# A change to a kernel

A Trainium2 kernel in Tile for eight cores. Each change is traced through the code before it is run; then its result is given, and at the end why.

## The inputs

From the reference program:

~~~python
kernel_name = 'mk_pixart_seq_d1_seqx_r4_5fe24f'
~~~

The reference program's inputs, by name, type and shape, before any split over the cores:

~~~text
x: bfloat16 [16, 256, 256]
cond_1024: bfloat16 [16, 256]
ctx_1024: bfloat16 [16, 256, 256]
L0_xcond_W_mod: bfloat16 [256, 1536]
L0_xcond_b_mod: bfloat16 [1536]
L0_xcond_W_qkv: bfloat16 [256, 768]
L0_xcond_b_qkv: bfloat16 [768]
L0_xcond_W_proj: bfloat16 [256, 256]
L0_xcond_b_proj: bfloat16 [256]
L0_xcond_W_qc: bfloat16 [256, 256]
L0_xcond_b_qc: bfloat16 [256]
L0_xcond_W_kvc: bfloat16 [256, 512]
L0_xcond_b_kvc: bfloat16 [512]
L0_xcond_W_cproj: bfloat16 [256, 256]
L0_xcond_b_cproj: bfloat16 [256]
L0_xcond_W_mlp1: bfloat16 [256, 1024]
L0_xcond_b_mlp1: bfloat16 [1024]
L0_xcond_W_mlp2: bfloat16 [1024, 256]
L0_xcond_b_mlp2: bfloat16 [256]
~~~

## The kernel

This version passes the check below.

~~~python
from concourse import mybir
from concourse.libnrt import PhysicalAddress
from concourse.masks import make_identity
from concourse.replica_groups import get_dma_mask_from_physical, logical_to_physical_core_id
ACT = mybir.ActivationFunctionType
ALU = mybir.AluOpType
BF = mybir.dt.bfloat16
F32 = mybir.dt.float32
EPS = 1e-6
W8 = ("core_a", "core_b", "hbm")
def input_shard_spec():
    return {
        "x": (W8, None, None),
        "cond_1024": (W8, None),
        "ctx_1024": (W8, None, None),
    }
def kernel(tc, ins, outs):
    nc = tc.nc
    out = outs[0]
    g = lambda n: ins["L0_xcond_" + n]
    with (
        tc.sbuf_pool(name="w", bufs=1) as wp,
        tc.psum_pool(name="ps", bufs=2) as pS,
        tc.psum_pool(name="pm", bufs=4) as pM,
    ):
        sb = lambda shape, dt, name: wp.tile(shape, dt, name=name)
        misc = lambda name, dt=F32: pM.tile([128, 512], dt, name=name, tag="M")
        xt = [sb([128, 2, 256], BF, f"x{b}") for b in range(2)]
        ct = [sb([128, 2, 256], BF, f"c{b}") for b in range(2)]
        rows = sb([32, 128], BF, "rows")
        brow = sb([1, 5, 256], BF, "brow")
        bgate = sb([1, 2, 256], BF, "bgate")
        wmod = sb([128, 2, 1536], BF, "wmod")
        wqkv = sb([128, 2, 768], BF, "wqkv")
        wproj = sb([128, 2, 256], BF, "wproj")
        wqc = sb([128, 2, 256], BF, "wqc")
        wkvc = sb([128, 2, 512], BF, "wkvc")
        wcproj = sb([128, 2, 256], BF, "wcproj")
        wm1 = sb([128, 2, 1024], BF, "wm1")
        wm2 = sb([128, 8, 256], BF, "wm2")
        kc = lambda w: w.rearrange("(k p) n -> p k n", p=128)
        tok = lambda t, b: t[b].rearrange("(p j) d -> p j d", j=2)
        vec = lambda v, lo, n: v[lo * 128:(lo + n) * 128].rearrange("(c p) -> c p", p=128)
        row = lambda v, lo: v[lo:lo + 256].unsqueeze(0)
        nc.scalar.preload_act_table_set("natural_log_exp_and_others")
        nc.sync.dma_start(out=xt[0][:], in_=tok(ins["x"], 0))
        nc.scalar.dma_start(out=rows[28:32, :], in_=ins["cond_1024"].rearrange("b (k p) -> (b k) p", p=128))
        nc.sync.dma_start(out=wmod[:, :, 0:512], in_=kc(g("W_mod"))[:, :, 0:512])
        nc.scalar.dma_start(out=rows[0:12, :], in_=vec(g("b_mod"), 0, 12))
        nc.gpsimd.dma_start(out=rows[12:16, :], in_=vec(g("b_qkv"), 0, 4))
        nc.gpsimd.dma_start(out=rows[16:18, :], in_=vec(g("b_qc"), 0, 2))
        nc.gpsimd.dma_start(out=rows[18:20, :], in_=vec(g("b_kvc"), 0, 2))
        nc.gpsimd.dma_start(out=rows[20:28, :], in_=vec(g("b_mlp1"), 0, 8))
        nc.sync.dma_start(out=wqkv[:], in_=kc(g("W_qkv")))
        nc.sync.dma_start(out=xt[1][:], in_=tok(ins["x"], 1))
        nc.scalar.dma_start(out=ct[0][:], in_=tok(ins["ctx_1024"], 0))
        nc.sync.dma_start(out=wkvc[:], in_=kc(g("W_kvc")))
        nc.sync.dma_start(out=wmod[:, :, 512:768], in_=kc(g("W_mod"))[:, :, 512:768])
        nc.sync.dma_start(out=wproj[:], in_=kc(g("W_proj")))
        for i, (nm, lo) in enumerate([("b_qkv", 512), ("b_proj", 0), ("b_kvc", 256), ("b_cproj", 0), ("b_mlp2", 0)]):
            nc.gpsimd.dma_start(out=brow[:, i, :], in_=row(g(nm), lo))
        nc.gpsimd.dma_start(out=bgate[:, 0, :], in_=row(g("b_mod"), 512))
        nc.gpsimd.dma_start(out=bgate[:, 1, :], in_=row(g("b_mod"), 1280))
        nc.sync.dma_start(out=wqc[:], in_=kc(g("W_qc")))
        nc.sync.dma_start(out=ct[1][:], in_=tok(ins["ctx_1024"], 1))
        nc.sync.dma_start(out=wcproj[:], in_=kc(g("W_cproj")))
        nc.sync.dma_start(out=wmod[:, :, 768:1536], in_=kc(g("W_mod"))[:, :, 768:1536])
        nc.sync.dma_start(out=wm1[:], in_=kc(g("W_mlp1")))
        nc.sync.dma_start(out=wm2[:], in_=kc(g("W_mlp2")))
        ident = sb([128, 128], BF, "ident")
        make_identity(nc, ident[:])
        ones = sb([1, 256], BF, "ones")
        nc.vector.memset(ones[:], 1.0)
        mhalf = sb([128, 2], F32, "mhalf")
        nc.vector.memset(mhalf[:], -0.5)
        epsb = sb([128, 1], F32, "epsb")
        nc.vector.memset(epsb[:], EPS)
        par = sb([128, 2], F32, "par")
        pm = misc("par_ps")
        nc.vector.memset(par[:], 0.0)
        idr = ident[:].rearrange("p (a e s) -> p a e s", e=2, s=16)
        for e in range(2):
            nc.vector.tensor_reduce(par[:, e:e + 1], idr[:, :, e, :], axis=mybir.AxisListType.XY, op=ALU.add)
        vaug = {}
        for b in range(2):
            for a in "sc":
                vaug[a, b] = sb([128, 2, 16, 17], BF, f"vaug{a}{b}")
                nc.gpsimd.memset(vaug[a, b][:, :, :, 16:17], 1.0)
        def stats(src, name, on_pool):
            st = sb([128, 2, 6], F32, name + "st")
            mv = sb([128, 2, 2], F32, name + "mv")
            rs = sb([128, 2], F32, name + "rs")
            for j in range(2):
                nc.vector.bn_stats(st[:, j, :], src[:, j, :])
                nc.vector.bn_aggr(mv[:, j, :], st[:, j, :])
            if on_pool:
                ve = sb([128, 2], F32, name + "ve")
                nc.vector.tensor_scalar(ve[:], mv[:, :, 1], EPS, None, ALU.add)
                nc.gpsimd.tensor_tensor(rs[:], ve[:], mhalf[:], ALU.pow)
            else:
                lv = sb([128, 2], F32, name + "lv")
                nc.scalar.activation(lv[:], mv[:, :, 1], ACT.Ln, bias=epsb[:])
                nc.scalar.activation(rs[:], lv[:], ACT.Exp, scale=-0.5)
            return mv, rs
        def norm_T(src, name, on_pool, scale=None, shift=None, eng=None):
            eng = eng or nc.vector
            mv, rs = stats(src, name, on_pool)
            xn = sb([128, 2, 256], BF, name + "xn")
            for j in range(2):
                nc.vector.tensor_scalar(xn[:, j, :], src[:, j, :], mv[:, j, 0:1], rs[:, j:j + 1], ALU.subtract, ALU.mult)
            xT = sb([128, 2, 256], BF, name + "xT")
            tp = misc(name + "tp", BF)
            tpv = tp[:].rearrange("p (c t) -> p c t", c=2)
            for c in range(2):
                for j in range(2):
                    nc.tensor.transpose(tpv[:, c, j * 128:(j + 1) * 128], xn[:, j, c * 128:(c + 1) * 128], ident[:])
            if scale is None:
                nc.vector.tensor_copy(xT[:], tpv)
            else:
                for c in range(2):
                    nc.vector.tensor_scalar(xT[:, c, :], tpv[:, c, :], scale(c), shift(c), ALU.mult, ALU.add)
            return xT
        def chan_proj(w, lo, xT, name):
            ps = misc(name)
            psv = ps[:].rearrange("p (m t) -> p m t", m=2)
            for m in range(2):
                for k in range(2):
                    nc.tensor.matmul(psv[:, m, :], lhsT=w[:, k, lo + m * 128: lo + (m + 1) * 128], rhs=xT[:, k, :], start=k == 0, stop=k == 1)
            return psv
        def tok_proj(w, lo, xT, bias, name, nk=2):
            ps = misc(name)
            psv = ps[:].rearrange("p (j d) -> p j d", j=2)
            for j in range(2):
                for k in range(nk):
                    nc.tensor.matmul(psv[:, j, :], lhsT=xT[:, k, j * 128:(j + 1) * 128], rhs=w[:, k, lo:lo + 256], start=k == 0, stop=False)
                nc.tensor.matmul(psv[:, j, :], lhsT=ones[:, 0:128], rhs=bias, start=False, stop=True)
            return psv
        def q_evac(psv, bcol, name):
            q = sb([128, 2, 256], BF, name)
            for m in range(2):
                nc.vector.tensor_scalar(q[:, m, :], psv[:, m, :], bcol(m), None, ALU.add)
            return q
        def k_evac(psv, bcol, name):
            k = sb([128, 2, 2, 256], BF, name)
            for m in range(2):
                for e in range(2):
                    nc.vector.tensor_scalar(k[:, m, e, :], psv[:, m, :], bcol(m), par[:, e:e + 1], ALU.add, ALU.mult)
            return k
        def v_evac(psv, va):
            nc.vector.tensor_copy(va[:, :, :, 0:16], psv.rearrange("p j (h d) -> p j h d", d=16))
        def attention(q, k, va, name):
            pv = [misc(f"{name}pv{t}") for t in range(2)]
            for c in range(2):
                for e in range(2):
                    for gp in range(2):
                        S = pS.tile([128, 2, 2, 256], F32, name=f"{name}S", tag="S")
                        for kk in range(2):
                            for u in range(2):
                                r = 32 * (2 * gp + u)
                                nc.tensor.matmul(S[:, u, kk, :], lhsT=k[r:r + 32, c, e, kk * 128:(kk + 1) * 128], rhs=q[r:r + 32, c, :], start=True, stop=True, tile_position=(r, 0))
                        P = wp.tile([128, 2, 2, 256], BF, name=f"{name}P", tag="P", bufs=8)
                        nc.scalar.activation(P[:], S[:], ACT.Exp, scale=0.25)
                        for u in range(2):
                            h = c * 8 + (2 * gp + u) * 2 + e
                            for t in range(2):
                                for kk in range(2):
                                    nc.tensor.matmul(pv[t][:, h * 17:h * 17 + 17], lhsT=P[:, u, kk, t * 128:(t + 1) * 128], rhs=va[:, kk, h, :], start=kk == 0, stop=kk == 1)
            o = sb([128, 2, 256], BF, name + "o")
            oT = sb([128, 2, 256], BF, name + "oT")
            tp = misc(name + "tp", BF)
            tpv = tp[:].rearrange("p (c t) -> p c t", c=2)
            for t in range(2):
                pvv = pv[t][:, 0:272].rearrange("p (h d) -> p h d", d=17)
                rec = sb([128, 16], F32, f"{name}rec{t}")
                nc.vector.reciprocal(rec[:], pvv[:, :, 16])
                nc.vector.tensor_tensor(o[:, t, :].rearrange("p (h d) -> p h d", d=16), pvv[:, :, 0:16], rec[:].unsqueeze(2).to_broadcast([128, 16, 16]), ALU.mult)
                for c in range(2):
                    nc.tensor.transpose(tpv[:, c, t * 128:(t + 1) * 128], o[:, t, c * 128:(c + 1) * 128], ident[:])
            nc.vector.tensor_copy(oT[:], tpv)
            return oT
        cols_ps = misc("cols_ps", BF)
        nc.tensor.transpose(cols_ps[:, 0:32], rows[:], ident[0:32, 0:32])
        cols = sb([128, 32], F32, "cols")
        nc.vector.tensor_copy(cols[:], cols_ps[:, 0:32])
        col = lambda i: cols[:, i:i + 1]
        cl = sb([128, 4], F32, "cl")
        ce = sb([128, 4], F32, "ce")
        sl = sb([128, 2, 2], BF, "sl")
        nc.vector.tensor_scalar(cl[:], cols[:, 28:32], -80.0, None, ALU.max)
        nc.scalar.activation(ce[:], cl[:], ACT.Exp, scale=-1.0)
        nc.vector.tensor_scalar(ce[:], ce[:], 1.0, None, ALU.add)
        nc.vector.reciprocal(ce[:], ce[:])
        nc.vector.tensor_tensor(sl[:].rearrange("p b k -> p (b k)"), ce[:], cols[:, 28:32], ALU.mult)
        mod = sb([128, 8, 2], F32, "mod")
        def mod_cols(i0, src0, name):
            ps = misc(name)
            for i in range(4):
                for k in range(2):
                    nc.tensor.matmul(ps[:, 2 * i:2 * i + 2], lhsT=wmod[:, k, (src0 + i) * 128:(src0 + i + 1) * 128], rhs=sl[:, :, k], start=k == 0, stop=k == 1)
            for i in range(4):
                nc.vector.tensor_scalar(mod[:, i0 + i, :], ps[:, 2 * i:2 * i + 2], col(src0 + i), 1.0 if i >= 2 else 0.0, ALU.add, ALU.add)
        sbc = sb([128, 2, 2, 128], BF, "sbc")
        def gate_bc(lo, bi, b, name):
            ps = misc(name)
            for k in range(2):
                nc.tensor.matmul(ps[:, 0:256], lhsT=sbc[:, b, k, :], rhs=wmod[:, k, lo:lo + 256], start=k == 0, stop=False)
            nc.tensor.matmul(ps[:, 0:256], lhsT=ones[:, 0:128], rhs=bgate[:, bi, :], start=False, stop=True)
            gt = sb([128, 256], BF, name + "s")
            nc.vector.tensor_copy(gt[:], ps[:, 0:256])
            return gt
        wpg, bpg, wm2g, bm2g = [], [], [], []
        def gate_a():
            for b in range(2):
                ga = gate_bc(512, 0, b, f"ga{b}")
                w = sb([128, 2, 256], BF, f"wpg{b}")
                for k in range(2):
                    nc.gpsimd.tensor_tensor(w[:, k, :], wproj[:, k, :], ga[:], ALU.mult)
                br = sb([1, 256], BF, f"bpg{b}")
                nc.gpsimd.tensor_tensor(br[:], brow[:, 1, :], ga[0:1, :], ALU.mult)
                wpg.append(w)
                bpg.append(br)
        def gate_m():
            for b in range(2):
                gm = gate_bc(1280, 1, b, f"gm{b}")
                w = sb([128, 8, 256], BF, f"wm2g{b}")
                for k in range(8):
                    nc.gpsimd.tensor_tensor(w[:, k, :], wm2[:, k, :], gm[:], ALU.mult)
                br = sb([1, 256], BF, f"bm2g{b}")
                nc.gpsimd.tensor_tensor(br[:], brow[:, 4, :], gm[0:1, :], ALU.mult)
                wm2g.append(w)
                bm2g.append(br)
        def self_prep(b):
            n = f"s{b}"
            xT = norm_T(xt[b], n, False, lambda c: mod[:, 2 + c, b:b + 1], lambda c: mod[:, c, b:b + 1])
            qp = chan_proj(wqkv, 0, xT, n + "qp")
            q = q_evac(qp, lambda m: col(12 + m), n + "q")
            kp = chan_proj(wqkv, 256, xT, n + "kp")
            k = k_evac(kp, lambda m: col(14 + m), n + "k")
            vp = tok_proj(wqkv, 512, xT, brow[:, 0, :], n + "vp")
            v_evac(vp, vaug["s", b])
            return q, k
        def ctx_prep(b):
            n = f"t{b}"
            cT = norm_T(ct[b], n, True)
            kp = chan_proj(wkvc, 0, cT, n + "kp")
            k = k_evac(kp, lambda m: col(18 + m), n + "k")
            vp = tok_proj(wkvc, 256, cT, brow[:, 2, :], n + "vp")
            v_evac(vp, vaug["c", b])
            return k
        def post_self(b, oT):
            n = f"u{b}"
            pp = tok_proj(wpg[b], 0, oT, bpg[b][:], n + "pp")
            x1 = sb([128, 2, 256], F32, n + "x1")
            nc.vector.tensor_tensor(x1[:], pp, xt[b][:], ALU.add)
            xT = norm_T(x1, n, True)
            qp = chan_proj(wqc, 0, xT, n + "qp")
            q = q_evac(qp, lambda m: col(16 + m), n + "q")
            return x1, q
        def post_cross(b, oT, x1):
            n = f"v{b}"
            pp = tok_proj(wcproj, 0, oT, brow[:, 3, :], n + "pp")
            x2 = sb([128, 2, 256], F32, n + "x2")
            nc.vector.tensor_tensor(x2[:], pp, x1[:], ALU.add)
            xT = norm_T(x2, n, True, lambda c: mod[:, 6 + c, b:b + 1], lambda c: mod[:, 4 + c, b:b + 1])
            return x2, xT
        def mlp(b, x2, xT, y):
            n = f"m{b}"
            hT = sb([128, 8, 256], BF, n + "h")
            for i in range(4):
                hp = chan_proj(wm1, 256 * i, xT, f"{n}hp{i}")
                for m in range(2):
                    nc.scalar.activation(hT[:, 2 * i + m, :], hp[:, m, :], ACT.Gelu_apprx_tanh, bias=col(20 + 2 * i + m))
            yp = tok_proj(wm2g[b], 0, hT, bm2g[b][:], n + "yp", nk=8)
            nc.vector.tensor_tensor(y, yp, x2[:], ALU.add)
        mod_cols(0, 0, "modA")
        q0, k0 = self_prep(0)
        oT0 = attention(q0, k0, vaug["s", 0], "as0")
        q1, k1 = self_prep(1)
        nc.vector.tensor_copy(sbc[:], sl[:].unsqueeze(3).to_broadcast([128, 2, 2, 128]))
        gate_a()
        oT1 = attention(q1, k1, vaug["s", 1], "as1")
        kc0 = ctx_prep(0)
        x10, qc0 = post_self(0, oT0)
        cT0 = attention(qc0, kc0, vaug["c", 0], "ac0")
        kc1 = ctx_prep(1)
        x11, qc1 = post_self(1, oT1)
        mod_cols(4, 6, "modM")
        gate_m()
        cT1 = attention(qc1, kc1, vaug["c", 1], "ac1")
        y = sb([128, 2, 2, 256], BF, "y")
        x20, mT0 = post_cross(0, cT0, x10)
        mlp(0, x20, mT0, y[:, 0])
        x21, mT1 = post_cross(1, cT1, x11)
        mlp(1, x21, mT1, y[:, 1])
        every = sb([128, 8, 1024], BF, "every")
        ov = out.rearrange("(r b) (p j) d -> p r b (j d)", r=8, p=128)
        ev = every[:].rearrange("p r (b f) -> p r b f", b=2)
        mine = y[:].rearrange("p b j d -> p (b j d)")
        with tc.collective(replica_groups=[list(range(8))], shared_outs=[every[:]], sems=7) as cc:
            for arm in tc.SwitchCoreId([mybir.EngineType.Pool, mybir.EngineType.SP]):
                r = arm.logical % 8
                phys = lambda i: PhysicalAddress.from_phys(logical_to_physical_core_id(arm.logical - r + i, arm.node_id_4))
                if r == 0:
                    cc.wait_entry_barrier(synchronizes=[])
                    nc.sync.dma_start(out=ov[:, 0], in_=y[:].rearrange("p b j d -> p b (j d)"))
                    for s in range(1, 8):
                        mask = get_dma_mask_from_physical(phys(s).phys, arm.pa.phys)
                        cc.wait_inc(cc.sems[s - 1], bin(mask).count("1"), acquire=[every[:, s]])
                        nc.sync.dma_start(out=ov[:, s], in_=ev[:, s])
                else:
                    dst = phys(0)
                    mask = get_dma_mask_from_physical(arm.pa.phys, dst.phys)
                    cc.remote_dma(every[:, r], mine, remote_sem=cc.sems[r - 1], pid=dst.pnc, routing_id=dst.rid, dma_engine_mask=mask)
~~~

## The check

Each version is built for the chip and then run in the instruction-level simulator with its race detector on. The run must end, and the outputs must be finite and agree with the reference within bounds. A version can fail by a data race, a semaphore race, a deadlock, NaN or inf, wrong values, a read of memory that it has not written, or a refusal by the build. The simulator fills memory that was never written with NaN and refuses most reads of bytes that still belong to an earlier tile. Tile gives a tile its slot at its first write; tiles of one tag take their slots in the order in which the code first writes them, while other ready work may be reordered; a deadlock over slots is found when the kernel is built. The race detector takes semaphore waits and drains, with what follows from them, as order. Queue order serves between TensorE's matmuls and transposes, except in the row-tile case below; on another engine it does not order a compute instruction's write after an earlier compute instruction's read, whatever the distance. It also counts as data races, when nothing orders them, two engines on one PSUM bank and 32-partition quadrant, reads included; two matmuls from different row tiles of one tiling mode into one bank and quadrant; and two Pool instructions in which different Q7 cores both read or both write the same 16 partitions, the cores being counted from each operand's start partition. A wait on an engine's compute instruction covers its earlier compute instructions. Most reads of SBUF or PSUM bytes last written under another tensor's name are refused, padding included.

## Change 1, to the kernel above

~~~diff
--- before.py
+++ after.py
@@ -4,9 +4,11 @@
 from concourse.replica_groups import get_dma_mask_from_physical, logical_to_physical_core_id
 ACT = mybir.ActivationFunctionType
 ALU = mybir.AluOpType
+AX = mybir.AxisListType
 BF = mybir.dt.bfloat16
 F32 = mybir.dt.float32
 EPS = 1e-6
+SAFE = 57600.0
 W8 = ("core_a", "core_b", "hbm")
 def input_shard_spec():
     return {
@@ -21,14 +23,22 @@
     with (
         tc.sbuf_pool(name="w", bufs=1) as wp,
         tc.psum_pool(name="ps", bufs=2) as pS,
-        tc.psum_pool(name="pm", bufs=4) as pM,
+        tc.psum_pool(name="pv", bufs=1) as pV,
+        tc.psum_pool(name="pm", bufs=1) as pM,
     ):
         sb = lambda shape, dt, name: wp.tile(shape, dt, name=name)
-        misc = lambda name, dt=F32: pM.tile([128, 512], dt, name=name, tag="M")
+        mbank = pM.tile([128, 2, 256], F32, name="mbank")
+        turn = [0]
+        def half(name):
+            turn[0] ^= 1
+            return mbank[:, turn[0], :]
+        halfb = lambda name: half(name).bitcast(BF)
+        big = lambda name: pS.tile([128, 3, 2, 256], F32, name=name, tag="S")
         xt = [sb([128, 2, 256], BF, f"x{b}") for b in range(2)]
         ct = [sb([128, 2, 256], BF, f"c{b}") for b in range(2)]
-        rows = sb([32, 128], BF, "rows")
-        brow = sb([1, 5, 256], BF, "brow")
+        rowsA = sb([22, 128], BF, "rowsA")
+        rowsB = sb([14, 128], BF, "rowsB")
+        brow = sb([1, 3, 256], BF, "brow")
         bgate = sb([1, 2, 256], BF, "bgate")
         wmod = sb([128, 2, 1536], BF, "wmod")
         wqkv = sb([128, 2, 768], BF, "wqkv")
@@ -40,58 +50,60 @@
         wm2 = sb([128, 8, 256], BF, "wm2")
         kc = lambda w: w.rearrange("(k p) n -> p k n", p=128)
         tok = lambda t, b: t[b].rearrange("(p j) d -> p j d", j=2)
-        vec = lambda v, lo, n: v[lo * 128:(lo + n) * 128].rearrange("(c p) -> c p", p=128)
+        vec = lambda v: v.rearrange("(c p) -> c p", p=128)
         row = lambda v, lo: v[lo:lo + 256].unsqueeze(0)
+        nc.sync.dma_start(out=xt[0][:], in_=tok(ins["x"], 0))
+        nc.scalar.dma_start(out=rowsA[0:4, :], in_=ins["cond_1024"].rearrange("b (k p) -> (b k) p", p=128))
         nc.scalar.preload_act_table_set("natural_log_exp_and_others")
-        nc.sync.dma_start(out=xt[0][:], in_=tok(ins["x"], 0))
-        nc.scalar.dma_start(out=rows[28:32, :], in_=ins["cond_1024"].rearrange("b (k p) -> (b k) p", p=128))
         nc.sync.dma_start(out=wmod[:, :, 0:512], in_=kc(g("W_mod"))[:, :, 0:512])
-        nc.scalar.dma_start(out=rows[0:12, :], in_=vec(g("b_mod"), 0, 12))
-        nc.gpsimd.dma_start(out=rows[12:16, :], in_=vec(g("b_qkv"), 0, 4))
-        nc.gpsimd.dma_start(out=rows[16:18, :], in_=vec(g("b_qc"), 0, 2))
-        nc.gpsimd.dma_start(out=rows[18:20, :], in_=vec(g("b_kvc"), 0, 2))
-        nc.gpsimd.dma_start(out=rows[20:28, :], in_=vec(g("b_mlp1"), 0, 8))
+        nc.scalar.dma_start(out=rowsA[4:16, :], in_=vec(g("b_mod")))
+        nc.scalar.dma_start(out=rowsA[16:22, :], in_=vec(g("b_qkv")))
         nc.sync.dma_start(out=wqkv[:], in_=kc(g("W_qkv")))
         nc.sync.dma_start(out=xt[1][:], in_=tok(ins["x"], 1))
-        nc.scalar.dma_start(out=ct[0][:], in_=tok(ins["ctx_1024"], 0))
-        nc.sync.dma_start(out=wkvc[:], in_=kc(g("W_kvc")))
+        nc.sync.dma_start(out=ct[0][:], in_=tok(ins["ctx_1024"], 0))
         nc.sync.dma_start(out=wmod[:, :, 512:768], in_=kc(g("W_mod"))[:, :, 512:768])
         nc.sync.dma_start(out=wproj[:], in_=kc(g("W_proj")))
-        for i, (nm, lo) in enumerate([("b_qkv", 512), ("b_proj", 0), ("b_kvc", 256), ("b_cproj", 0), ("b_mlp2", 0)]):
-            nc.gpsimd.dma_start(out=brow[:, i, :], in_=row(g(nm), lo))
-        nc.gpsimd.dma_start(out=bgate[:, 0, :], in_=row(g("b_mod"), 512))
-        nc.gpsimd.dma_start(out=bgate[:, 1, :], in_=row(g("b_mod"), 1280))
+        nc.sync.dma_start(out=wkvc[:], in_=kc(g("W_kvc")))
+        nc.sync.dma_start(out=ct[1][:], in_=tok(ins["ctx_1024"], 1))
         nc.sync.dma_start(out=wqc[:], in_=kc(g("W_qc")))
-        nc.sync.dma_start(out=ct[1][:], in_=tok(ins["ctx_1024"], 1))
         nc.sync.dma_start(out=wcproj[:], in_=kc(g("W_cproj")))
         nc.sync.dma_start(out=wmod[:, :, 768:1536], in_=kc(g("W_mod"))[:, :, 768:1536])
         nc.sync.dma_start(out=wm1[:], in_=kc(g("W_mlp1")))
         nc.sync.dma_start(out=wm2[:], in_=kc(g("W_mlp2")))
         ident = sb([128, 128], BF, "ident")
         make_identity(nc, ident[:])
+        nc.gpsimd.dma_start(out=bgate[:, 0, :], in_=row(g("b_mod"), 512))
+        nc.gpsimd.dma_start(out=brow[:, 0, :], in_=row(g("b_proj"), 0))
+        nc.gpsimd.dma_start(out=rowsB[0:2, :], in_=vec(g("b_qc")))
+        nc.gpsimd.dma_start(out=rowsB[2:6, :], in_=vec(g("b_kvc")))
+        nc.gpsimd.dma_start(out=rowsB[6:14, :], in_=vec(g("b_mlp1")))
+        nc.gpsimd.dma_start(out=brow[:, 1, :], in_=row(g("b_cproj"), 0))
+        nc.gpsimd.dma_start(out=bgate[:, 1, :], in_=row(g("b_mod"), 1280))
+        nc.gpsimd.dma_start(out=brow[:, 2, :], in_=row(g("b_mlp2"), 0))
         ones = sb([1, 256], BF, "ones")
         nc.vector.memset(ones[:], 1.0)
         mhalf = sb([128, 2], F32, "mhalf")
         nc.vector.memset(mhalf[:], -0.5)
         epsb = sb([128, 1], F32, "epsb")
         nc.vector.memset(epsb[:], EPS)
+        vaug = {}
+        for a in "sc":
+            for b in range(2):
+                vaug[a, b] = sb([128, 2, 16, 17], BF, f"vaug{a}{b}")
+                nc.vector.memset(vaug[a, b][:, :, :, 16:17], 1.0)
+        blk8 = sb([128, 8], BF, "blk8")
         par = sb([128, 2], F32, "par")
-        pm = misc("par_ps")
-        nc.vector.memset(par[:], 0.0)
-        idr = ident[:].rearrange("p (a e s) -> p a e s", e=2, s=16)
-        for e in range(2):
-            nc.vector.tensor_reduce(par[:, e:e + 1], idr[:, :, e, :], axis=mybir.AxisListType.XY, op=ALU.add)
-        vaug = {}
-        for b in range(2):
-            for a in "sc":
-                vaug[a, b] = sb([128, 2, 16, 17], BF, f"vaug{a}{b}")
-                nc.gpsimd.memset(vaug[a, b][:, :, :, 16:17], 1.0)
+        with nc.allow_low_precision("sums of 0/1 entries"):
+            nc.vector.tensor_reduce(blk8[:], ident[:].rearrange("p (h s) -> p h s", s=16), axis=AX.X, op=ALU.add)
+        nc.vector.tensor_reduce(par[:], blk8[:].rearrange("p (a e) -> p e a", e=2), axis=AX.X, op=ALU.add)
+        rmin = sb([1, 4], F32, "rmin")
         def stats(src, name, on_pool):
             st = sb([128, 2, 6], F32, name + "st")
             mv = sb([128, 2, 2], F32, name + "mv")
             rs = sb([128, 2], F32, name + "rs")
             for j in range(2):
                 nc.vector.bn_stats(st[:, j, :], src[:, j, :])
+            for j in range(2):
                 nc.vector.bn_aggr(mv[:, j, :], st[:, j, :])
             if on_pool:
                 ve = sb([128, 2], F32, name + "ve")
@@ -102,196 +114,288 @@
                 nc.scalar.activation(lv[:], mv[:, :, 1], ACT.Ln, bias=epsb[:])
                 nc.scalar.activation(rs[:], lv[:], ACT.Exp, scale=-0.5)
             return mv, rs
-        def norm_T(src, name, on_pool, scale=None, shift=None, eng=None):
-            eng = eng or nc.vector
+        def norm_T(src, name, xT, on_pool, eng, mod_b=None):
             mv, rs = stats(src, name, on_pool)
             xn = sb([128, 2, 256], BF, name + "xn")
             for j in range(2):
-                nc.vector.tensor_scalar(xn[:, j, :], src[:, j, :], mv[:, j, 0:1], rs[:, j:j + 1], ALU.subtract, ALU.mult)
-            xT = sb([128, 2, 256], BF, name + "xT")
-            tp = misc(name + "tp", BF)
-            tpv = tp[:].rearrange("p (c t) -> p c t", c=2)
+                eng.tensor_scalar(xn[:, j, :], src[:, j, :], mv[:, j, 0:1], rs[:, j:j + 1], ALU.subtract, ALU.mult)
+            yield
+            tp = halfb(name + "tp")
+            tpv = tp.rearrange("p (c t) -> p c t", c=2)
             for c in range(2):
                 for j in range(2):
                     nc.tensor.transpose(tpv[:, c, j * 128:(j + 1) * 128], xn[:, j, c * 128:(c + 1) * 128], ident[:])
-            if scale is None:
+            if mod_b is None:
                 nc.vector.tensor_copy(xT[:], tpv)
             else:
+                i0, b = mod_b
                 for c in range(2):
-                    nc.vector.tensor_scalar(xT[:, c, :], tpv[:, c, :], scale(c), shift(c), ALU.mult, ALU.add)
-            return xT
-        def chan_proj(w, lo, xT, name):
-            ps = misc(name)
-            psv = ps[:].rearrange("p (m t) -> p m t", m=2)
+                    nc.vector.tensor_scalar(xT[:, c, :], tpv[:, c, :], mod[:, i0 + 2 + c, b:b + 1], mod[:, i0 + c, b:b + 1], ALU.mult, ALU.add)
+            yield
+        def chan_mm(ps, w, lo, xT):
+            for k in range(2):
+                nc.tensor.matmul(ps, lhsT=w[:, k, lo:lo + 128], rhs=xT[:, k, :], start=k == 0, stop=k == 1)
+        def tok_mm(ps, w, lo, xT, j, bias, nk=2):
+            for k in range(nk):
+                nc.tensor.matmul(ps, lhsT=xT[:, k, j * 128:(j + 1) * 128], rhs=w[:, k, lo:lo + 256], start=k == 0, stop=bias is None and k == nk - 1)
+            if bias is not None:
+                nc.tensor.matmul(ps, lhsT=ones[:, 0:128], rhs=bias, start=False, stop=True)
+        def bias_evac(dst, ps, bcol, on_act):
+            if on_act:
+                nc.scalar.activation(dst, ps, ACT.Identity, bias=bcol)
+            else:
+                nc.vector.tensor_scalar(dst, ps, bcol, None, ALU.add)
+        def make_q(w, lo, xT, bcol, q, n, on_act=False):
             for m in range(2):
-                for k in range(2):
-                    nc.tensor.matmul(psv[:, m, :], lhsT=w[:, k, lo + m * 128: lo + (m + 1) * 128], rhs=xT[:, k, :], start=k == 0, stop=k == 1)
-            return psv
-        def tok_proj(w, lo, xT, bias, name, nk=2):
-            ps = misc(name)
-            psv = ps[:].rearrange("p (j d) -> p j d", j=2)
-            for j in range(2):
-                for k in range(nk):
-                    nc.tensor.matmul(psv[:, j, :], lhsT=xT[:, k, j * 128:(j + 1) * 128], rhs=w[:, k, lo:lo + 256], start=k == 0, stop=False)
-                nc.tensor.matmul(psv[:, j, :], lhsT=ones[:, 0:128], rhs=bias, start=False, stop=True)
-            return psv
-        def q_evac(psv, bcol, name):
-            q = sb([128, 2, 256], BF, name)
-            for m in range(2):
-                nc.vector.tensor_scalar(q[:, m, :], psv[:, m, :], bcol(m), None, ALU.add)
-            return q
-        def k_evac(psv, bcol, name):
-            k = sb([128, 2, 2, 256], BF, name)
-            for m in range(2):
-                for e in range(2):
-                    nc.vector.tensor_scalar(k[:, m, e, :], psv[:, m, :], bcol(m), par[:, e:e + 1], ALU.add, ALU.mult)
-            return k
-        def v_evac(psv, va):
-            nc.vector.tensor_copy(va[:, :, :, 0:16], psv.rearrange("p j (h d) -> p j h d", d=16))
-        def attention(q, k, va, name):
-            pv = [misc(f"{name}pv{t}") for t in range(2)]
-            for c in range(2):
-                for e in range(2):
-                    for gp in range(2):
-                        S = pS.tile([128, 2, 2, 256], F32, name=f"{name}S", tag="S")
-                        for kk in range(2):
-                            for u in range(2):
-                                r = 32 * (2 * gp + u)
-                                nc.tensor.matmul(S[:, u, kk, :], lhsT=k[r:r + 32, c, e, kk * 128:(kk + 1) * 128], rhs=q[r:r + 32, c, :], start=True, stop=True, tile_position=(r, 0))
-                        P = wp.tile([128, 2, 2, 256], BF, name=f"{name}P", tag="P", bufs=8)
-                        nc.scalar.activation(P[:], S[:], ACT.Exp, scale=0.25)
-                        for u in range(2):
-                            h = c * 8 + (2 * gp + u) * 2 + e
-                            for t in range(2):
-                                for kk in range(2):
-                                    nc.tensor.matmul(pv[t][:, h * 17:h * 17 + 17], lhsT=P[:, u, kk, t * 128:(t + 1) * 128], rhs=va[:, kk, h, :], start=kk == 0, stop=kk == 1)
-            o = sb([128, 2, 256], BF, name + "o")
-            oT = sb([128, 2, 256], BF, name + "oT")
-            tp = misc(name + "tp", BF)
-            tpv = tp[:].rearrange("p (c t) -> p c t", c=2)
-            for t in range(2):
-                pvv = pv[t][:, 0:272].rearrange("p (h d) -> p h d", d=17)
-                rec = sb([128, 16], F32, f"{name}rec{t}")
-                nc.vector.reciprocal(rec[:], pvv[:, :, 16])
-                nc.vector.tensor_tensor(o[:, t, :].rearrange("p (h d) -> p h d", d=16), pvv[:, :, 0:16], rec[:].unsqueeze(2).to_broadcast([128, 16, 16]), ALU.mult)
-                for c in range(2):
-                    nc.tensor.transpose(tpv[:, c, t * 128:(t + 1) * 128], o[:, t, c * 128:(c + 1) * 128], ident[:])
-            nc.vector.tensor_copy(oT[:], tpv)
-            return oT
-        cols_ps = misc("cols_ps", BF)
-        nc.tensor.transpose(cols_ps[:, 0:32], rows[:], ident[0:32, 0:32])
-        cols = sb([128, 32], F32, "cols")
-        nc.vector.tensor_copy(cols[:], cols_ps[:, 0:32])
-        col = lambda i: cols[:, i:i + 1]
-        cl = sb([128, 4], F32, "cl")
-        ce = sb([128, 4], F32, "ce")
+                ps = half(f"{n}qp{m}")
+                chan_mm(ps[:], w, lo + m * 128, xT)
+                bias_evac(q[:, m, :], ps[:], bcol(m), on_act)
+                yield
+        def make_v(w, lo, xT, va, n, on_act=False):
+            for j in range(2):
+                ps = half(f"{n}vp{j}")
+                tok_mm(ps[:], w, lo, xT, j, None)
+                src = ps.rearrange("p (h d) -> p h d", d=16)
+                if on_act:
+                    nc.scalar.copy(va[:, j, :, 0:16], src)
+                else:
+                    nc.vector.tensor_copy(va[:, j, :, 0:16], src)
+                yield
+        def norms(t, n, eng):
+            sq = sb([128, 2, 256], BF, n + "sq")
+            eng.tensor_tensor(sq[:], t[:], t[:], ALU.mult)
+            yield
+            ps = half(n + "np")
+            for i in range(4):
+                c, tt = i // 2, i % 2
+                nc.tensor.matmul(ps[:, i * 8:i * 8 + 8], lhsT=sq[:, c, tt * 128:(tt + 1) * 128], rhs=blk8[:], start=True, stop=True)
+            mx = sb([128, 1], BF, n + "mx")
+            nc.vector.tensor_reduce(mx[:], ps[:, 0:32], axis=AX.X, op=ALU.max)
+            yield
+            pr = half(n + "pr")
+            nc.tensor.matmul(pr[0:1, 0:128], lhsT=mx[:], rhs=ident[:], start=True, stop=True)
+            m1 = sb([1, 1], F32, n + "m1")
+            nc.vector.tensor_reduce(m1[:], pr[0:1, 0:128], axis=AX.X, op=ALU.max)
+            res[n] = m1
+            yield
+        res = {}
+        def guard_r(n, ai, qn, kn):
+            t = sb([1, 2], F32, n + "t")
+            rb = sb([1, 1], BF, n + "rb")
+            nc.vector.tensor_scalar(t[:, 0:1], res[qn][:], res[kn][:], 1e-30, ALU.mult, ALU.max)
+            nc.vector.reciprocal(t[:, 1:2], t[:, 0:1])
+            nc.vector.tensor_scalar(rmin[:, ai:ai + 1], t[:, 1:2], SAFE, 1.0, ALU.mult, ALU.min)
+            nc.vector.tensor_copy(rb[:], rmin[:, ai:ai + 1])
+            ps = half(n + "rp")
+            nc.tensor.matmul(ps[:, 0:1], lhsT=ones[:, 0:128], rhs=rb[:], start=True, stop=True)
+            pr = sb([128, 2], F32, n + "parr")
+            nc.vector.tensor_tensor(pr[:], par[:], ps[:, 0:1].to_broadcast([128, 2]), ALU.mult)
+            res[n] = pr
+            yield
+        def mask_k(k, kf, scale, eng, on_act=False):
+            for e in range(2):
+                if e == 1 and on_act:
+                    nc.scalar.activation(k[:, :, e, :], kf[:], ACT.Copy, scale=scale[:, e:e + 1])
+                else:
+                    eng.tensor_scalar(k[:, :, e, :], kf[:], scale[:, e:e + 1], None, ALU.mult)
+            yield
+        colsA = sb([128, 22], F32, "colsA")
+        colsB = sb([128, 14], F32, "colsB")
         sl = sb([128, 2, 2], BF, "sl")
-        nc.vector.tensor_scalar(cl[:], cols[:, 28:32], -80.0, None, ALU.max)
-        nc.scalar.activation(ce[:], cl[:], ACT.Exp, scale=-1.0)
-        nc.vector.tensor_scalar(ce[:], ce[:], 1.0, None, ALU.add)
-        nc.vector.reciprocal(ce[:], ce[:])
-        nc.vector.tensor_tensor(sl[:].rearrange("p b k -> p (b k)"), ce[:], cols[:, 28:32], ALU.mult)
         mod = sb([128, 8, 2], F32, "mod")
+        cA = lambda i: colsA[:, i:i + 1]
+        cB = lambda i: colsB[:, i:i + 1]
         def mod_cols(i0, src0, name):
-            ps = misc(name)
+            ps = half(name)
             for i in range(4):
                 for k in range(2):
                     nc.tensor.matmul(ps[:, 2 * i:2 * i + 2], lhsT=wmod[:, k, (src0 + i) * 128:(src0 + i + 1) * 128], rhs=sl[:, :, k], start=k == 0, stop=k == 1)
             for i in range(4):
-                nc.vector.tensor_scalar(mod[:, i0 + i, :], ps[:, 2 * i:2 * i + 2], col(src0 + i), 1.0 if i >= 2 else 0.0, ALU.add, ALU.add)
+                nc.vector.tensor_scalar(mod[:, i0 + i, :], ps[:, 2 * i:2 * i + 2], cA(4 + src0 + i), 1.0 if i >= 2 else 0.0, ALU.add, ALU.add)
+        def cond_path():
+            ps = halfb("colsA_ps")
+            nc.tensor.transpose(ps[:, 0:22], rowsA[:], ident[0:22, 0:22])
+            nc.vector.tensor_copy(colsA[:], ps[:, 0:22])
+            cl = sb([128, 4], F32, "cl")
+            ce = sb([128, 4], F32, "ce")
+            nc.vector.tensor_scalar(cl[:], colsA[:, 0:4], -80.0, None, ALU.max)
+            nc.scalar.activation(ce[:], cl[:], ACT.Exp, scale=-1.0)
+            nc.vector.tensor_scalar(ce[:], ce[:], 1.0, None, ALU.add)
+            nc.vector.reciprocal(ce[:], ce[:])
+            nc.vector.tensor_tensor(sl[:].rearrange("p b k -> p (b k)"), ce[:], colsA[:, 0:4], ALU.mult)
+            mod_cols(0, 0, "modA")
+        def colsB_path():
+            ps = halfb("colsB_ps")
+            nc.tensor.transpose(ps[:, 0:14], rowsB[:], ident[0:14, 0:14])
+            nc.vector.tensor_copy(colsB[:], ps[:, 0:14])
+            yield
         sbc = sb([128, 2, 2, 128], BF, "sbc")
-        def gate_bc(lo, bi, b, name):
-            ps = misc(name)
+        def sbc_path():
+            nc.gpsimd.tensor_copy(sbc[:], sl[:].unsqueeze(3).to_broadcast([128, 2, 2, 128]))
+            yield
+        wpg = [sb([128, 2, 256], BF, f"wpg{b}") for b in range(2)]
+        wm2g = [sb([128, 8, 256], BF, f"wm2g{b}") for b in range(2)]
+        bpg = [sb([1, 256], BF, f"bpg{b}") for b in range(2)]
+        bm2g = [sb([1, 256], BF, f"bm2g{b}") for b in range(2)]
+        def gate(b, lo, bi, w, wg, nk, bi2, bg_row, n):
+            ps = half(n)
             for k in range(2):
-                nc.tensor.matmul(ps[:, 0:256], lhsT=sbc[:, b, k, :], rhs=wmod[:, k, lo:lo + 256], start=k == 0, stop=False)
-            nc.tensor.matmul(ps[:, 0:256], lhsT=ones[:, 0:128], rhs=bgate[:, bi, :], start=False, stop=True)
-            gt = sb([128, 256], BF, name + "s")
-            nc.vector.tensor_copy(gt[:], ps[:, 0:256])
-            return gt
-        wpg, bpg, wm2g, bm2g = [], [], [], []
-        def gate_a():
-            for b in range(2):
-                ga = gate_bc(512, 0, b, f"ga{b}")
-                w = sb([128, 2, 256], BF, f"wpg{b}")
-                for k in range(2):
-                    nc.gpsimd.tensor_tensor(w[:, k, :], wproj[:, k, :], ga[:], ALU.mult)
-                br = sb([1, 256], BF, f"bpg{b}")
-                nc.gpsimd.tensor_tensor(br[:], brow[:, 1, :], ga[0:1, :], ALU.mult)
-                wpg.append(w)
-                bpg.append(br)
-        def gate_m():
-            for b in range(2):
-                gm = gate_bc(1280, 1, b, f"gm{b}")
-                w = sb([128, 8, 256], BF, f"wm2g{b}")
-                for k in range(8):
-                    nc.gpsimd.tensor_tensor(w[:, k, :], wm2[:, k, :], gm[:], ALU.mult)
-                br = sb([1, 256], BF, f"bm2g{b}")
-                nc.gpsimd.tensor_tensor(br[:], brow[:, 4, :], gm[0:1, :], ALU.mult)
-                wm2g.append(w)
-                bm2g.append(br)
+                nc.tensor.matmul(ps[:], lhsT=sbc[:, b, k, :], rhs=wmod[:, k, lo:lo + 256], start=k == 0, stop=False)
+            nc.tensor.matmul(ps[:], lhsT=ones[:, 0:128], rhs=bgate[:, bi, :], start=False, stop=True)
+            gt = sb([128, 256], BF, n + "s")
+            nc.vector.tensor_copy(gt[:], ps[:])
+            for k in range(nk):
+                nc.gpsimd.tensor_tensor(wg[:, k, :], w[:, k, :], gt[:], ALU.mult)
+            nc.gpsimd.tensor_tensor(bg_row[:], brow[:, bi2, :], gt[0:1, :], ALU.mult)
+            yield
+        T = {}
+        for b in range(2):
+            for nm in ("sx", "tx", "ux", "vx", "sq", "skf", "cq", "ckf"):
+                T[nm, b] = sb([128, 2, 256], BF, f"{nm}{b}")
+            for nm in ("sk", "ck"):
+                T[nm, b] = sb([128, 2, 2, 256], BF, f"{nm}{b}")
+            for nm in ("so", "co"):
+                T[nm, b] = sb([128, 2, 256], BF, f"{nm}{b}")
+                T[nm + "t", b] = sb([128, 2, 256], BF, f"{nm}t{b}")
+            for nm in ("x1", "x2"):
+                T[nm, b] = sb([128, 2, 256], F32, f"{nm}{b}")
         def self_prep(b):
             n = f"s{b}"
-            xT = norm_T(xt[b], n, False, lambda c: mod[:, 2 + c, b:b + 1], lambda c: mod[:, c, b:b + 1])
-            qp = chan_proj(wqkv, 0, xT, n + "qp")
-            q = q_evac(qp, lambda m: col(12 + m), n + "q")
-            kp = chan_proj(wqkv, 256, xT, n + "kp")
-            k = k_evac(kp, lambda m: col(14 + m), n + "k")
-            vp = tok_proj(wqkv, 512, xT, brow[:, 0, :], n + "vp")
-            v_evac(vp, vaug["s", b])
-            return q, k
+            a = b == 0
+            yield from norm_T(xt[b], n, T["sx", b], not a, nc.vector if a else nc.gpsimd, (0, b))
+            yield from make_q(wqkv, 0, T["sx", b], lambda m: cA(16 + m), T["sq", b], n, a)
+            yield from make_q(wqkv, 256, T["sx", b], lambda m: cA(18 + m), T["skf", b], n + "k", a)
+            yield from norms(T["sq", b], n + "nq", nc.vector)
+            yield from norms(T["skf", b], n + "nk", nc.vector)
+            yield from guard_r(n + "g", b, n + "nq", n + "nk")
+            yield from mask_k(T["sk", b], T["skf", b], res[n + "g"], nc.vector if a else nc.gpsimd, a)
+            yield from make_v(wqkv, 512, T["sx", b], vaug["s", b], n, a)
         def ctx_prep(b):
             n = f"t{b}"
-            cT = norm_T(ct[b], n, True)
-            kp = chan_proj(wkvc, 0, cT, n + "kp")
-            k = k_evac(kp, lambda m: col(18 + m), n + "k")
-            vp = tok_proj(wkvc, 256, cT, brow[:, 2, :], n + "vp")
-            v_evac(vp, vaug["c", b])
-            return k
-        def post_self(b, oT):
+            yield from norm_T(ct[b], n, T["tx", b], True, nc.gpsimd)
+            yield from make_q(wkvc, 0, T["tx", b], lambda m: cB(2 + m), T["ckf", b], n)
+            yield from make_v(wkvc, 256, T["tx", b], vaug["c", b], n)
+            yield from norms(T["ckf", b], n + "nk", nc.gpsimd)
+        def post_self(b):
             n = f"u{b}"
-            pp = tok_proj(wpg[b], 0, oT, bpg[b][:], n + "pp")
-            x1 = sb([128, 2, 256], F32, n + "x1")
-            nc.vector.tensor_tensor(x1[:], pp, xt[b][:], ALU.add)
-            xT = norm_T(x1, n, True)
-            qp = chan_proj(wqc, 0, xT, n + "qp")
-            q = q_evac(qp, lambda m: col(16 + m), n + "q")
-            return x1, q
-        def post_cross(b, oT, x1):
+            for j in range(2):
+                ps = half(f"{n}pp{j}")
+                tok_mm(ps[:], wpg[b], 0, T["sot", b], j, bpg[b][:])
+                nc.vector.tensor_tensor(T["x1", b][:, j, :], ps[:], xt[b][:, j, :], ALU.add)
+                yield
+            yield from norm_T(T["x1", b], n, T["ux", b], True, nc.vector)
+            yield from make_q(wqc, 0, T["ux", b], lambda m: cB(m), T["cq", b], n)
+            yield from norms(T["cq", b], n + "nq", nc.vector)
+            yield from guard_r(n + "g", 2 + b, n + "nq", f"t{b}nk")
+            yield from mask_k(T["ck", b], T["ckf", b], res[n + "g"], nc.gpsimd)
+        def post_cross(b):
             n = f"v{b}"
-            pp = tok_proj(wcproj, 0, oT, brow[:, 3, :], n + "pp")
-            x2 = sb([128, 2, 256], F32, n + "x2")
-            nc.vector.tensor_tensor(x2[:], pp, x1[:], ALU.add)
-            xT = norm_T(x2, n, True, lambda c: mod[:, 6 + c, b:b + 1], lambda c: mod[:, 4 + c, b:b + 1])
-            return x2, xT
-        def mlp(b, x2, xT, y):
-            n = f"m{b}"
-            hT = sb([128, 8, 256], BF, n + "h")
-            for i in range(4):
-                hp = chan_proj(wm1, 256 * i, xT, f"{n}hp{i}")
-                for m in range(2):
-                    nc.scalar.activation(hT[:, 2 * i + m, :], hp[:, m, :], ACT.Gelu_apprx_tanh, bias=col(20 + 2 * i + m))
-            yp = tok_proj(wm2g[b], 0, hT, bm2g[b][:], n + "yp", nk=8)
-            nc.vector.tensor_tensor(y, yp, x2[:], ALU.add)
-        mod_cols(0, 0, "modA")
-        q0, k0 = self_prep(0)
-        oT0 = attention(q0, k0, vaug["s", 0], "as0")
-        q1, k1 = self_prep(1)
-        nc.vector.tensor_copy(sbc[:], sl[:].unsqueeze(3).to_broadcast([128, 2, 2, 128]))
-        gate_a()
-        oT1 = attention(q1, k1, vaug["s", 1], "as1")
-        kc0 = ctx_prep(0)
-        x10, qc0 = post_self(0, oT0)
-        cT0 = attention(qc0, kc0, vaug["c", 0], "ac0")
-        kc1 = ctx_prep(1)
-        x11, qc1 = post_self(1, oT1)
-        mod_cols(4, 6, "modM")
-        gate_m()
-        cT1 = attention(qc1, kc1, vaug["c", 1], "ac1")
+            for j in range(2):
+                ps = half(f"{n}pp{j}")
+                tok_mm(ps[:], wcproj, 0, T["cot", b], j, brow[:, 1, :])
+                nc.vector.tensor_tensor(T["x2", b][:, j, :], ps[:], T["x1", b][:, j, :], ALU.add)
+                yield
+            yield from norm_T(T["x2", b], n, T["vx", b], True, nc.vector, (4, b))
+        def finish_chunk(a, b, c, pv):
+            n = f"f{a}{b}{c}"
+            o = T[a + "o", b]
+            pvv = pv[:, 0:272].rearrange("p (t h d) -> p t h d", t=2, d=17)
+            rec = sb([128, 2, 8], F32, n + "rec")
+            nc.vector.reciprocal(rec[:], pvv[:, :, :, 16])
+            nc.vector.tensor_tensor(
+                o[:, :, c * 128:(c + 1) * 128].rearrange("p t (h d) -> p t h d", d=16),
+                pvv[:, :, :, 0:16], rec[:].unsqueeze(3).to_broadcast([128, 2, 8, 16]), ALU.mult)
+            yield
+            tp = halfb(n + "tp")
+            for t in range(2):
+                nc.tensor.transpose(tp[:, t * 128:(t + 1) * 128], o[:, t, c * 128:(c + 1) * 128], ident[:])
+            bcol = cA(20 + c) if a == "s" else cB(4 + c)
+            nc.vector.tensor_scalar(T[a + "ot", b][:, c, :], tp[:, 0:256], bcol, None, ALU.add)
+            yield
+        def chain(*gens):
+            for x in gens:
+                yield from x
+        def weave(*gens):
+            gens = list(gens)
+            while gens:
+                for x in list(gens):
+                    if next(x, "end") == "end":
+                        gens.remove(x)
+                    else:
+                        yield
+        def drain(x):
+            for _ in x:
+                pass
+        order = [("s", 0), ("s", 1), ("c", 0), ("c", 1)]
+        units = [(a, b, c, e, gr) for a, b in order for c in range(2) for e in range(2) for gr in range(4)]
+        tiles = [units[i:i + 3] for i in range(0, len(units), 3)]
+        bg_for = {
+            ("s", 0): lambda: weave(chain(self_prep(1)), chain(sbc_path(), colsB_path(), gate(0, 512, 0, wproj, wpg[0], 2, 0, bpg[0], "ga0"), gate(1, 512, 0, wproj, wpg[1], 2, 0, bpg[1], "ga1"))),
+            ("s", 1): lambda: weave(post_self(0), ctx_prep(0)),
+            ("c", 0): lambda: weave(post_self(1), chain(ctx_prep(1), late_mod(), gate(0, 1280, 1, wm2, wm2g[0], 8, 2, bm2g[0], "gm0"), gate(1, 1280, 1, wm2, wm2g[1], 8, 2, bm2g[1], "gm1"))),
+            ("c", 1): lambda: post_cross(0),
+        }
+        def late_mod():
+            mod_cols(4, 6, "modM")
+            yield
+        pvt = {}
+        pend = []
+        def do_pv(us, P):
+            for u, (a, b, c, e, gr) in enumerate(us):
+                hl = gr * 2 + e
+                if (a, b, c) not in pvt:
+                    pvt[a, b, c] = [pV.tile([128, 512], F32, name=f"pv{a}{b}{c}", tag="V"), 0]
+                pv = pvt[a, b, c][0]
+                for t in range(2):
+                    for kk in range(2):
+                        nc.tensor.matmul(pv[:, t * 136 + hl * 17:t * 136 + hl * 17 + 17], lhsT=P[:, u, kk, t * 128:(t + 1) * 128], rhs=vaug[a, b][:, kk, c * 8 + hl, :], start=kk == 0, stop=kk == 1)
+                pvt[a, b, c][1] += 1
+                if pvt[a, b, c][1] == 8:
+                    drain(finish_chunk(a, b, c, pv))
+        cond_path()
+        drain(self_prep(0))
+        bg = bg_for["s", 0]()
+        cur = ("s", 0)
+        for i, us in enumerate(tiles):
+            S = big("S")
+            for kk in range(2):
+                for u, (a, b, c, e, gr) in enumerate(us):
+                    r = 32 * gr
+                    nc.tensor.matmul(S[:, u, kk, :], lhsT=T[a + "k", b][r:r + 32, c, e, kk * 128:(kk + 1) * 128], rhs=T[a + "q", b][r:r + 32, c, :], start=True, stop=True, tile_position=(r, 0))
+            P = wp.tile([128, 3, 2, 256], BF, name="P", tag="P", bufs=6)
+            nc.scalar.activation(P[:, 0:len(us)], S[:, 0:len(us)], ACT.Exp, scale=0.25)
+            pend.append((us, P))
+            if len(pend) > 1:
+                do_pv(*pend.pop(0))
+            nxt = tiles[i + 1][-1][:2] if i + 1 < len(tiles) else None
+            if nxt != cur and nxt is not None:
+                drain(bg)
+                while pend:
+                    do_pv(*pend.pop(0))
+                cur = nxt
+                bg = bg_for[cur]()
+            else:
+                for _ in range(5):
+                    next(bg, None)
+        while pend:
+            do_pv(*pend.pop(0))
+        drain(bg)
         y = sb([128, 2, 2, 256], BF, "y")
-        x20, mT0 = post_cross(0, cT0, x10)
-        mlp(0, x20, mT0, y[:, 0])
-        x21, mT1 = post_cross(1, cT1, x11)
-        mlp(1, x21, mT1, y[:, 1])
+        hT = [sb([128, 8, 256], BF, f"hT{b}") for b in range(2)]
+        def mlp(b):
+            for i0, n in ((0, 6), (6, 2)):
+                S = big(f"h{b}{i0}")
+                for i in range(n):
+                    ps = S[:, i // 2, i % 2, :]
+                    chan_mm(ps, wm1, (i0 + i) * 128, T["vx", b])
+                    nc.scalar.activation(hT[b][:, i0 + i, :], ps, ACT.Gelu_apprx_tanh, bias=cB(6 + i0 + i))
+            for j in range(2):
+                ps = half(f"y{b}{j}")
+                tok_mm(ps[:], wm2g[b], 0, hT[b], j, bm2g[b][:], nk=8)
+                nc.vector.tensor_tensor(y[:, b, j, :], ps[:], T["x2", b][:, j, :], ALU.add)
+        drain(post_cross(1))
+        mlp(0)
+        mlp(1)
         every = sb([128, 8, 1024], BF, "every")
         ov = out.rearrange("(r b) (p j) d -> p r b (j d)", r=8, p=128)
         ev = every[:].rearrange("p r (b f) -> p r b f", b=2)
~~~

### Trace

1. Hunks in order.
- Constants: `AX` and `SAFE` are added.
- Pools: `pS` tag "S" becomes `[128, 3, 2, 256]` F32 with two slots. `pV` has one slot. `pM` holds one tile, `mbank`, used by halves through `half`.
- `rows` splits into `rowsA` (22 rows) and `rowsB` (14 rows). `brow` keeps 3 rows and the v biases leave it.
- DMAs are reordered. The `vaug` memsets move to VectorE. `par` is rebuilt through `blk8`.
- `norm_T`, `make_q`, `make_v`, `norms`, `guard_r`, `mask_k`, `gate`, `self_prep`, `ctx_prep`, `post_self` and `post_cross` become generators or work on pre-made tiles `T`.
- Attention becomes 64 units cut in threes, with `pend`, `do_pv`, `finish_chunk` and a background generator `bg`.
- `mlp` uses `big` tiles for the hidden layer.

2. PSUM space. One "S" tile is 3·2·256·4 = 6144 bytes, which is 3 banks; two slots take 6. `pV` `[128, 512]` F32 is 1 bank and `mbank` is 1 bank. The total is 8, and the Trainium skill gives 8 banks per partition. It fits exactly.

3. Do the halves of `mbank` break each other's accumulation? The PSUM page of the Trainium skill says `first_mm` clears bits over the whole 2 KiB bank, so two open groups would corrupt a sum. Every generator issues its whole group, `start=k == 0` through the stop, before any `yield`; for example `tok_mm` runs all k and the bias before returning. In written order no two groups are open in the bank. Cleared bits do not alter data in the other half. Same-bank accesses by two engines within one tensor are serialised by the builder. No fault in the written order.

4. Columns. `rowsA`: cond 0–3, `b_mod` 4–15, `b_qkv` 16–21. `cA(4 + src0 + i)` is b_mod, `cA(16 + m)` is q, `cA(18 + m)` is k, `cA(20 + c)` is v. `rowsB`: `b_qc` 0–1, k 2–3, v 4–5, mlp1 6–13; `cB(6 + i0 + i)` reaches 13. The v bias added after normalisation equals the bias added before, because the weights sum to 1. The indices agree.

5. `par`. `blk8[p, h]` is 1 where p // 16 == h. The view `"p (a e) -> p e a"` summed over a gives 1 where (p // 16) % 2 == e, as before. The bf16 sum stands inside `allow_low_precision`. `mx` is bf16 from a max, not a sum; whether the builder's precision check looks at max is not printed.

6. Row tiles in S. For tile 0 the units have gr 0, 1, 2. Unit u writes bank u with r = 32·gr for both kk, so within one S tile a bank sees one row tile only. Last tile: 64 = 21·3 + 1, so `us` has one unit and `S[:, 0:1]` reads only the bank written. Both are sound.

7. `pv` columns. hl = gr·2 + e is 0–7; t·136 + hl·17 + 17 ends at 272. Eight units fill a chunk, and then `finish_chunk` runs before the next "V" tile is first written. The middle tile 5 holds units 15, 16, 17: unit 15 closes chunk (s, 0, 1), and only then does unit 16 open (s, 1, 0). Slot order holds.

8. `res` keys. `post_self` calls `guard_r(n + "g", 2 + b, n + "nq", f"t{b}nk")` at its 10th step (2 + 2 + 2 + 3 before it). `ctx_prep` sets `res["t0nk"]` in its 9th step (2 + 2 + 2 + 3), woven one for one. The key exists in time.

9. Is everything `bg` reads written by then? The first boundary is taken by hand. Units 0–15 are (s, 0); tile 4 holds 12, 13, 14 and tile 5 holds 15, 16, 17.
- i = 4: S for tile 4 is issued, `pend` is [tile 3, tile 4], and tile 3 goes to `do_pv`. `nxt = tiles[5][-1][:2]` takes unit 17, so it is ("s", 1), unlike `cur`. `drain(bg)` completes `self_prep(1)` and the gates. Then `while pend` does tile 4. Units done: 0–14. Chunk (s, 0, 1) owns units 8–15 and its count is 7, so `if pvt[a, b, c][1] == 8` is false. `cur` becomes ("s", 1), and `bg` becomes `weave(post_self(0), ctx_prep(0))`.
- i = 5: S for units 15–17 is issued and `pend` becomes [tile 5]. `if len(pend) > 1` is false, so no PV is done. `nxt` from tile 6 is ("s", 1), equal to `cur`, so `for _ in range(5): next(bg, None)` runs.

10. The first `next` enters `post_self(0)`: `tok_mm(ps[:], wpg[b], 0, T["sot", b], j, bpg[b][:])`. It reads `xT[:, k, j * 128:(j + 1) * 128]` for k = 0 and 1, so `T["sot", 0][:, 1, 0:128]`. The only writer of that half is `T[a + "ot", b][:, c, :]` in `finish_chunk("s", 0, 1)`, which is written at i = 6, when tile 5 leaves `pend`. At the read only c = 0 has been written.

11. Could the builder's dependencies move the write before the read? Dependencies follow the order of the code: the later write is a write after a read and must wait for the matmul. It cannot become the matmul's producer. `T["sot", 0]` is its own named tile with `bufs=1`, so no earlier value fills those bytes. The matmul reads bytes never written, which the simulator holds as NaN.

12. Remaining boundaries. Units 30, 31, 32 form tile 10, so at i = 9 the switch to ("c", 0) starts `post_self(1)` while (s, 1, 1) lacks units 30 and 31: the same fault. Unit 48 begins tile 16 exactly, so at i = 15 the drain covers 45–47 and (c, 0) is finished; `post_cross(0)` is sound there. After the loop everything is drained before `post_cross(1)`.

13. The collective tail still reads `y`, whose four parts `mlp` writes. Pool's new operands, in `mask_k`, `norms` and `xn`, are all in SBUF and start at partition 0. The collective tail does not precede the finding.

14. Weighing. The read of `T["sot", 0][:, 1, :]` before its writer is certain on every schedule, since the written order itself has it reversed. It is met in the first batch, ahead of its copy at unit 32. A build refusal over the bf16 max is only possible. The NaN that would spread into `x1` follows from the unwritten read. The forecast is a failure by a read of memory never written.

Verdict before the run: it reads memory that it has not written, or goes out of bounds (chance of passing: 4 in 100).

### Result

The version read memory that it had not written, or went out of bounds.

~~~text
concourse.bass_interp.WorkerFailure: Worker process crashed during simulation: 1 (exit code 1), 2 (exit code 1), 3 (exit code 1), 4 (exit code 1), 5 (exit code 1), 6 (exit code 1), 7 (exit code 1), 8 (exit code 1)
Worker 1 raised RuntimeError: Attempt to read data for sbuf tensor sot0_197 (id: 57) accessed memory that's uninitialized
(The other workers' errors are in this exception's `raised`, and on stderr.)
~~~

## Trying a fix

Step 10 found this: the `sot0` of worker 1's message is `T["sot", 0]`, read at i = 5. Background steps must wait until no old-phase unit sits in `us`. One test on `us[0]` also mends step 12's `post_self(1)` at i = 10 and keeps the early drain.

~~~diff
--- before.py
+++ after.py
@@ -375,5 +375,5 @@
                 cur = nxt
                 bg = bg_for[cur]()
-            else:
+            elif us[0][:2] == cur:
                 for _ in range(5):
                     next(bg, None)
~~~

At i = 5 and i = 10 the first unit is of the old phase, so `bg` stands still. At i = 6 and i = 11 `do_pv` finishes the mixed tile before `bg` moves. Both streams of each weave still move one for one, so the `res` keys hold, and later drains make up the skipped steps. No tile or slot is added. A race or wrong values hidden behind the stop remain the risk. Chance of passing: 83 in 100.

The patched version passed the check.

The run confirms that with the `elif` no unwritten read is left in the simulator; the patched version was not run on a chip. The patch cures the fault, since the finishing writes now come before `post_self` in code order. It puts off the five background steps at i = 5 and at i = 10, those of `ctx_prep` among them, which do not need `sot`. A wait inside `post_self` alone would have spared those.

## Why change 1 failed

The rule comes from the check's text: memory that the version has not written may as a rule not be read. Dependencies follow written order, so a later write cannot feed an earlier read.

The original kernel was protected because `attention` returned a finished `oT` before `post_self` was called with it. By the code a chip would multiply whatever bytes SBUF holds there into `x1`, so its values could be wrong (not run).

The trace in hindsight. Steps 9 and 10 decided it, and their numbers hold when recounted.

Step 12 has one slip: "at i = 9 the switch to ("c", 0) starts `post_self(1)`". At i = 9 only the generator is made; its first `next` comes at i = 10. Its fault at that boundary is real in the code, but the message printed from the failing run names only `sot0`. The patched version does not have it, since the same test on `us[0]` covers that tile.

Step 5 left open the bf16 max. The failing version reached simulation, so the build accepted it.

Step 13's list of Pool's new operands is not complete: the copy into `sbc` in `sbc_path` also moved to Pool, and so did the `ALU.pow` in `stats` for `self_prep(1)`, which now passes `on_pool` as true. Their operands too are in SBUF and start at partition 0, so the conclusion stands.

To carry over. When a fixed batch size makes the last unit of one phase share a tile with the next phase, check that whatever reads the final unit's result is written in the code after that result, and not just after the tiles already pending at the phase switch.
